# A change to a kernel

A Trainium2 kernel in raw Bass. Each change is traced through the code before it is run; then its result is given, and at the end why.

## The inputs

From the reference program:

~~~python
kernel_name = 'mk_decoder_postln_d1_seqx_r4_8301c0'
~~~

The reference program's inputs, by name, type and shape:

~~~text
x: float32 [2, 1024, 256]
ctx_1024: float32 [2, 77, 256]
mask_SxS2_bf1: bool [1024, 77]
L0_attn_w_qkv: float32 [256, 768]
L0_attn_w_proj: float32 [256, 256]
L0_xattn_Wq: float32 [256, 256]
L0_xattn_bq: float32 [256]
L0_xattn_Wk: float32 [256, 256]
L0_xattn_bk: float32 [256]
L0_xattn_Wv: float32 [256, 256]
L0_xattn_bv: float32 [256]
L0_xattn_Wo: float32 [256, 256]
L0_xattn_bo: float32 [256]
L0_ffn_w1_w: float32 [1024, 256]
L0_ffn_w1_s: float32 [1024]
L0_ffn_w2_w: float32 [1024, 256]
L0_ffn_w2_s: float32 [1024]
L0_ffn_h1_w: float32 [1024, 1024]
L0_ffn_h1_s: float32 [1024]
L0_ffn_h2_w: float32 [1024, 1024]
L0_ffn_h2_s: float32 [1024]
L0_ffn_w3_w: float32 [256, 1024]
L0_ffn_w3_s: float32 [256]
~~~

## The kernel

This version passes the check below. Parts that the changes do not touch are left out, as marked.

~~~python
from contextlib import ExitStack
import numpy as np
import concourse.bass as bass
from concourse import mybir
F32 = mybir.dt.float32
F32R = mybir.dt.float32r
BF16 = mybir.dt.bfloat16
U8 = mybir.dt.uint8
U16 = mybir.dt.uint16
I32 = mybir.dt.int32
ALU = mybir.AluOpType
ACT = mybir.ActivationFunctionType
AXX = mybir.AxisListType.X
P = 128
BATCH, T, D, H, HID, CTX = 2, 1024, 256, 16, 1024, 77
DH = D // H
NT = T // P
KD = D // P
KH = HID // P
NP = H // 2
NG = H // 4
SLOT = 64
MROW = 3 * DH
VW = DH + 1
VROW = H * VW + 16
CP = CTX + 1
CHUNK = 512
NC = T // CHUNK
SCALE = DH ** -0.5
EPS = 1e-5
NEG = -3.0e38
V_LAG = (NT, 5)
CTX_SLOT = (5, 1)
QKBUF = 5
PIECES = 22
# ... lines 36 to 38 left out
CHECK_PARTS = ((0, 7), (7, 14), (14, PIECES))
SCRATCH_PARTS = ((0, 5), (5, 10), (10, 14), (14, 18), (18, PIECES))
UNITS = [(hh, qt, half) for qt in range(NT) for half in range(1 + qt // 4) for hh in (1, 0)]
NU = len(UNITS)
STEPS = [(g, c, kb) for g in range(NG) for c in range(NC) for kb in range(4 * c + 4)]
LAST = len(STEPS)
NS = LAST // NG
CHUNKS = [(g, c) for g, c, kb in STEPS if kb == 0]
CHUNK_END = [1 + max(s for s in range(LAST) if STEPS[s][:2] == gc) for gc in CHUNKS]
def on_diagonal(s):
# ... lines 49 to 86 stand in the diff
            {(0, t): t - NT // 2 for t in range(NT // 2, NT)} | {(1, t): XG * t + X_NORM for t in range(NT)}
    lags = {"yt": (0, 0), "proj": (1, 1), "xt": (3, 3), "q": (4, None)}
    return [(what, k, t) for what, lag in lags.items() for k, t in first if lag[k] is not None and first[k, t] + lag[k] == s]
PER = dict(
# ... lines 91 to 97 stand in the diff
    ln_rstd=2 * NT, ln_done=2 * NT, xt_mm=2 * NT, xt_evac=2 * NT, q_mm=NT, q_add=NT, bo_add=NT, x_lo=NT,
    q_hi=NT, q_lo=NT, xunit_mm=XN, xmax_red=XN, xsub=XN, xturn_mm=XN, xexp_done=XN, xav_done=XN, xy_evac=NT, xy_mm=NT, xy_norm=2 * NT,
# ... lines 100 to 105 left out
Y_BANK, R_BANK = 6, 7
QK_BANKS = ((2, 3), (0, 1))
# ... lines 108 to 114 stand in the diff
F_BANKS = (2, 3, 4, 5)
NORM_BANKS = {"yt": 0, "xt": 0, "proj": 1, "q": 1}
def norm_before(what, k, t):
    uses = [u for name, steps in (("S", S_END), ("X", X_END)) for s in range(steps) for which in (("yt", "proj"), ("xt", "q"))
# ... lines 119 to 122 left out
          for layer, m in [(w, m) for m in range(KH) for w in ("w1", "w2")] + [("h1", m) for m in range(KH)]
          + [("h2", m) for m in range(KH)] + [("w3", i) for i in range(4)]]
# ... lines 125 to 131 stand in the diff
    (0, 0, ("w1", "w2"), ("X", 0, FFN_STEP), ("X", 0, X_END - 1)),
    (0, 0, ("h1",), ("Q", 1, 0), ("Q", 1, 5)),
# ... lines 134 to 139 left out
    (1, 0, ("w1", "w2"), ("X", 1, FFN_STEP), ("X", 1, X_END - 1)),
    (1, 0, ("h1",), ("F", 1, 0), ("F", 1, 7)),
    (1, 0, ("h2",), ("F", 1, 8), ("F", 1, 15)),
    (1, 0, ("w3",), ("F", 1, 16), ("F", 1, 19)),
    (1, 1, ("w1", "w2"), ("F", 1, 20), ("F", 1, 35)),
    (1, 1, ("h1",), ("F", 1, 36), ("F", 1, 43)),
    (1, 1, ("h2",), ("F", 1, 44), ("F", 1, 51)),
    (1, 1, ("w3",), ("F", 1, 52), ("F", 1, 55)),
# ... lines 148 to 163 left out
for _q, _c, _layers, _a, _b in PLAN:
    _a, _b = SLOT_AT[_a], SLOT_AT[_b]
    _work = products_in_order([(n, (layer, m)) for n, (c, layer, m) in enumerate(GROUPS) if c == _c and layer in _layers])
    for _j, (n, i) in enumerate(_work):
        _k = max(_a + _j * (_b - _a + 1) // len(_work), F_DONE.get((_q, n - len(F_BANKS)), -1) + 1)
        F_MM[_k].append((_q, n, i))
        F_START.setdefault((_q, n), _k)
        F_DONE[_q, n] = _k
# ... lines 172 to 175 left out
def ring_uses(n):
    c, layer, m = GROUPS[n]
    pieces = {"w1": [m // 2], "w2": [m // 2], "h1": [PIECE_H[0] + m], "h2": [PIECE_H[1] + m],
              "w3": [PIECE_W3, PIECE_W3 + 1]}[layer]
    return [PIECES * c + i for i in pieces]
# ... lines 181 to 187 stand in the diff
def decoder_layer(nc, a):
    with ExitStack() as ctx:
# ... lines 190 to 211 left out
        low_sums = sb("low_sums", [P, PIECES], F32)
# ... lines 213 to 234 left out
        O_V, O_QK, O_STAGE, O_T = 0, 9216, 25600, 33792
# ... lines 236 to 238 left out
        qk_tok = both("qk_tok", [P, 2, NP, NT, 2 * DH], F32, O_QK)
        x_tok = both("x_tok", [P, NT, D], F32, O_T + 3 * 8192)
        stage = [[at(q, f"stage_{n}", [P, NT * 2, 4, DH], F32R, O_STAGE + 4096 * i) for i, n in enumerate("qk")] for q in range(BATCH)]
# ... lines 242 to 272 left out
        bank_pair = [ctx.enter_context(nc.psum_tensor(f"bank_pair{i}", [P, 2, CHUNK], F32)) for i in range(4)]
        bank = [bank_pair[i // 2][:, i % 2] for i in range(8)]
# ... lines 275 to 282 left out
        S = {n: sem(n) for n in PER}
        for n in "warm_mm check_act check_op flag_mm flag_set".split():
            S[n] = sem(n)
        L = dict(
            a=a, act_raw=act_raw, bank=bank, bank_pair=bank_pair, xprob=xprob, bias_v=bias_v, bias_o=bias_o, bk_t=bk_t, blocks=blocks, bq_t=bq_t, causal_bf=causal_bf,
# ... lines 288 to 290 left out
            minus_half=minus_half, ones=ones, out_done=out_done, prob=prob, qk_tok=qk_tok, xdiff=xdiff, xmax=xmax, xq_f=xq_f, xq_hl=xq_hl, recip=recip,
            resid=resid, resid_f=resid_f, ring=ring, ring_moved=ring_moved, ring_in=ring_in, rope_a=rope_a, rope_b=rope_b, rope_in=rope_in, rstd=rstd,
            scale_w3=scale_w3, scales=scales, scratch_in=scratch_in, set_dve=set_dve, set_pool=set_pool, silu_sb=silu_sb,
            sin_t=sin_t, stage=stage, stats=stats, tok=tok, turned=turned, v_sb=v_sb, var_eps=var_eps, vx=vx, w_in=w_in,
# ... lines 295 to 298 left out
def build_layer(block, L, S):
    a = L["a"]
    bank, ident, tok, turned, stage, prob = (L[k] for k in ("bank", "ident", "tok", "turned", "stage", "prob"))
    x_t, qk_tok, x_tok, v_sb, y_sb, vx = (L[k] for k in ("x_t", "qk_tok", "x_tok", "v_sb", "y_sb", "vx"))
# ... lines 303 to 311 left out
    A_BANK, Y, R = [bank[i] for i in A_BANKS], bank[Y_BANK], bank[R_BANK]
    S_BANK = [bank[i] for i in S_BANKS]
    def wait(eng, q, name, n):
        eng.wait_ge(S[name], PER[name] * q + n)
    def first_sequence_done(eng):
        wait(eng, 0, "x_lo", NT)
    def round_bank(n):
        return Y if n < EARLY and n % 2 else R
# ... lines 320 to 327 stand in the diff
    def score_bank(s, j):
        n = 4 * s + j
        if n >= LATE_SCORE:
            return bank[LATE_S_BANKS[(n - LATE_SCORE) % 4]]
# ... lines 332 to 334 left out
    def norm_bank(what):
        return bank[NORM_BANKS[what]][:, 0:D]
# ... lines 337 to 344 stand in the diff
        return bank[F_BANKS[n % len(F_BANKS)]]
    def ring_tile(r):
# ... lines 347 to 354 left out
    def _(sp):
        def load_tokens(q, i):
            sl = slice(CHUNK * i, CHUNK * (i + 1))
            sp.dma_start(x_t[q][:, :, sl], a["x_t"][q].rearrange("(k p) t -> p k t", p=P)[:, :, sl]).then_inc(S[f"x_t_in{i}"], 16)
        def load_w_qkv(i, sl):
            sp.dma_start(L["w_qkv"][:, :, sl], a["w_qkv"].rearrange("(k p) n -> p k n", p=P)[:, :, sl]).then_inc(L["w_qkv_in"][i], 16)
        def load_context(q):
            sp.dma_start(ctx_t[q][:], a["ctx_t"][q].rearrange("(k p) t -> p k t", p=P)).then_inc(S["ctx_in"], 16)
            for i, n in enumerate(("w_k", "w_v")):
                sp.dma_start(w_kv[q][:, i], a[n].rearrange("(k p) n -> p k n", p=P)).then_inc(S["ctx_in"], 16)
# ... lines 365 to 372 stand in the diff
                    row = SLOT * hh + MROW + r
# ... lines 374 to 380 stand in the diff
                    sp.dma_start(x_tok[q][:], a["x"][q].rearrange("(t p) n -> p t n", p=P)).then_inc(S["x_in"], 16)
                move_rows(q, p)
        def fill_ring(r):
            if r >= RING:
                wait(sp, 0, "f_mm", RING_LAST[r - RING] + 1)
            if RING_MOVED[r]:
                wait(sp, 1, "v_mm", NT)
            sp.dma_start(ring_tile(r)[:], a["scratch"][r % PIECES]).then_inc(ring_in[r % RING], 16)
        def fill_home(n):
            if n == 0:
                wait(sp, 0, "f_mm", len(GROUPS))
            sp.dma_start(home[n][:], a["scratch"][n]).then_inc(home_in, 16)
        def store(q, t):
            wait(sp, q, "o_done", t + 1)
            sp.dma_start(a["out"][q].rearrange("(t p) n -> p t n", p=P)[:, t, :], tok[q][:, t, :]).then_inc(out_done, 16)
        load_tokens(0, 0)
        load_w_qkv(0, slice(0, 2 * D))
        sp.dma_start(L["cos_t"][:], a["cos"]).then_inc(L["rope_in"], 16)
        sp.dma_start(L["sin_t"][:], a["sin"]).then_inc(L["rope_in"], 16)
        load_tokens(0, 1)
        load_w_qkv(1, slice(2 * D, 3 * D))
        sp.dma_start(L["xmask_u8"][:], a["mask"].rearrange("(t p) k -> p t k", p=P)).then_inc(L["mask_in"], 16)
        load_context(0)
        for dst, name in ((L["bias_o"], "bo"), (L["scale_w3"], "s3")):
            sp.dma_start(dst[:], a[name].rearrange("(o n) -> o n", o=1).to_broadcast([P, D])).then_inc(w_in, 16)
        for name in ("w_proj", "w_q", "w_o"):
            sp.dma_start(L[name][:], a[name].rearrange("(k p) n -> p k n", p=P)).then_inc(w_in, 16)
        for dst, name in ((scales, "scales"), (L["bq_t"], "bq_t"), (L["bk_t"], "bk_t"), (L["blocks"], "blocks")):
# ... lines 409 to 418 stand in the diff
        load_tokens(1, 0)
        load_tokens(1, 1)
# ... lines 421 to 423 left out
        for k, (stage_name, q, s) in enumerate(SLOTS):
            for r in RING_FILL[k]:
                fill_ring(r)
            if stage_name == "S":
                attention(1, s)
                if 4 <= s < 4 + PIECES:
# ... lines 430 to 437 left out
        sp.wait_ge(out_done, 16 * NT * BATCH)
    @block.tensor
    def _(pe):
        mm = pe.matmul
        def project_qk(q, t):
# ... lines 443 to 446 left out
            for k in range(KD):
                i = mm(bank[QK_BANKS[q][t % 2]][:], x_t[q][:, k, P * t:P * (t + 1)], L["w_qkv"][:, k, 0:2 * D], start=k == 0, stop=k == KD - 1)
            i.then_inc(S["qk_mm"], 1)
        def project_v(q, t):
# ... lines 451 to 454 left out
            elif V_BANKS[q] == CTX_BANKS[q]:
                wait(pe, q, "ctx_add", 2)
            for k in range(KD):
                i = mm(bank[V_BANKS[q][t % 2]][:, 0:D], x_t[q][:, k, P * t:P * (t + 1)], L["w_qkv"][:, k, 2 * D:3 * D], start=k == 0, stop=k == KD - 1)
            i.then_inc(S["v_mm"], 1)
        def project_ctx(q):
            wait(pe, q, "ctx_in", 64)
            k_bank, v_bank = (bank[i] for i in CTX_BANKS[q])
            for half in range(KD):
                for k in range(KD):
                    m = mm(k_bank[:, P * half:P * half + CTX], w_kv[q][:, 0, k, P * half:P * (half + 1)], ctx_t[q][:, k], start=k == 0, stop=k == KD - 1)
            m.then_inc(S["ctx_mm"], 1)
            for k in range(KD):
# ... lines 468 to 483 stand in the diff
                t = 4 * (i // 2) + j
# ... lines 485 to 495 stand in the diff
            hh, qt, half = UNITS[u]
            k0, k1 = CHUNK * half, min(CHUNK * (half + 1), P * (qt + 1))
            out, r = unit_bank(q, n), slice(SLOT * hh, SLOT * (hh + 1))
            mm(out[:, 0:k1 - k0], qkt(q, p, 0)[r, P * qt:P * (qt + 1)], qkt(q, p, 1)[r, k0:k1], start=True, stop=True).then_inc(S["max_mm"], 1)
        def rows(q, p):
            wait(pe, q, "max_op", 3 * (p + 1))
            out = use_round(q, ("rows", p, 0))
            src = max_split[:, p % 2].rearrange("p h r t -> p (h r t)").bitcast(F32)
            pe.transpose(out[0:32, 0:P], src, ident[:]).then_inc(S["round_mm"], 1)
        def y_turn(q, n):
# ... lines 506 to 509 left out
            m.then_inc(S["round_mm"], 1)
        def score(q, s, j):
# ... lines 512 to 517 left out
            if n == LATE_SCORE:
                wait(pe, q, "max_red", NU * NP)
            if n > LATE_SCORE:
# ... lines 521 to 523 left out
            elif j == 0 and q == 0:
                wait(pe, q, "max_red", 2 * NU)
# ... lines 526 to 530 left out
        def values(q, s):
# ... lines 532 to 534 left out
            if on_diagonal(s):
                wait(pe, q, "select_done", 4 * sum(on_diagonal(i) for i in range(s + 1)))
            n = CHUNKS.index((g, c))
            if s == 0:
                pe.wait_ge(*consumer(q, EARLY - 1))
                pe.wait_ge(*consumer(q, EARLY - 2))
# ... lines 541 to 554 left out
        def y_to_features(q, k, t):
# ... lines 556 to 558 left out
            elif t in (0, NT // 2):
                wait(pe, q, "y_norm", 16 if t else 14)
            if n == 0:
                wait(pe, q, "max_red", NU * NP)
# ... lines 563 to 598 left out
        def x_unit(q, n):
            t, first = n // XG, 2 * (n % XG)
            if n == 0:
# ... lines 602 to 604 left out
                wait(pe, q, "max_red", NU * NP)
# ... lines 606 to 613 left out
            for part, (of_q, of_k) in enumerate(((0, 0), (0, 1), (1, 0))):
                for i in range(2):
                    half, r = (first + i) // 2, slice(SLOT * i, SLOT * (i + 1))
# ... lines 617 to 627 left out
        def x_values(q, n):
            t, first = n // XG, 2 * (n % XG)
            wait(pe, q, "xexp_done", n + 1)
            if n == 0:
                wait(pe, q, "y_evac", 2 * NG)
# ... lines 633 to 639 left out
        def x_y_turn(q, t):
# ... lines 641 to 643 left out
            else:
                wait(pe, q, "y_norm", 4 * NG)
# ... lines 646 to 666 left out
        def f_product(q, n, i, exact):
# ... lines 668 to 679 left out
            if q == 1 and n == i == 0:
                pe.wait_ge(home_in, 16 * PIECES)
# ... lines 682 to 687 left out
            else:
                src = hid[q][int(layer == "h2")]
# ... lines 690 to 693 left out
                if layer == "w3":
                    o = mm(out[:, 0:D], view(src[part][:, k, P * m:P * (m + 1)]), view(tile_w3(f_weights(q, n, k // 4)[:], k), True),
                           start=i == 0, stop=i == last)
                else:
                    o = mm(out[:], view(tile_h(f_weights(q, n, 0)[:], k), True), view(src[part][:, k]), start=i == 0, stop=i == last)
            if i == last:
                o.then_inc(S["f_mm"], 1)
        def f_products(slot, exact, part=0, parts=1):
            if slot is None:
# ... lines 703 to 706 left out
        def projections(q, t, slot=None, exact=True):
            if t < NT:
                project_qk(q, t)
            f_products(slot, exact)
            if t == CTX_SLOT[q]:
                project_ctx(q)
# ... lines 713 to 732 stand in the diff
                if j % 2:
                    f_products(slot, exact, j // 2, 2)
            norm_products(q, "S", s, ("yt", "proj"))
            if 0 <= s - 1 < LAST:
                values(q, s - 1)
            norm_products(q, "S", s, ("xt", "q"))
        def cross_attention(q, s, slot=None, exact=True):
            if s < XN:
                x_unit(q, s)
            norm_products(q, "X", s, ("yt", "proj"))
# ... lines 743 to 749 left out
            norm_products(q, "X", s, ("xt", "q"))
        def from_the_branch(exact):
            for k, (stage_name, q, s) in enumerate(SLOTS):
                if stage_name == "Q":
                    if s == 0:
                        first_sequence_done(pe)
                    projections(q, s, k, exact)
                if stage_name == "S":
                    attention(q, s, k, exact)
                if stage_name == "X":
                    cross_attention(q, s, k, exact)
                if stage_name == "F":
# ... lines 762 to 764 left out
            m = pe.transpose(R[:, P * (i % 4):P * (i % 4 + 1)], ident[:], ident[:])
        m.then_inc(S["warm_mm"], 1)
# ... lines 767 to 774 stand in the diff
        mm(bank[FLAG_BANK][0:1, 0:1], low_max[:], L["ones"][:], start=True, stop=True).then_inc(S["flag_mm"], 1)
# ... lines 776 to 784 left out
                from_the_branch(exact=False)
# ... lines 786 to 793 stand in the diff
                if n == i:
# ... lines 795 to 798 left out
        def v_evac(q, t):
# ... lines 800 to 802 left out
            act.activation(v_sb[q][:, t, 0:H * VW].rearrange("p (h w) -> p h w", w=VW)[:, :, 0:DH],
                           bank[V_BANKS[q][t % 2]][:, 0:D].rearrange("p (h e) -> p h e", e=DH), ACT.Copy).then_inc(S["v_evac"], 1)
        def turn_evac(q, p, i):
# ... lines 806 to 808 left out
            evac_round(q, ("turn", p, i), qkt(q, p, i % 2)[:, c:c + CHUNK], "turn_evac")
        def rows_evac(q, p):
            if p >= 2:
                wait(act, q, f"rows_in{p % 2}", 64 * (p // 2))
            evac_round(q, ("rows", p, 0), max_rows[:, p % 2], "rows_evac", 32, P)
        def exps(q, s, heads):
# ... lines 815 to 818 left out
            for j in heads:
                wait(act, q, "score_mm", 4 * s + j + 1)
# ... lines 821 to 827 stand in the diff
            n = NT * k + t
# ... lines 829 to 831 left out
            else:
                wait(act, q, "score_mm", 4 * NS * (NG - 1))
# ... lines 834 to 858 left out
        def x_y_evac(q, t):
            wait(act, q, "xav_done", XG * (t + 1))
# ... lines 861 to 867 stand in the diff
                c, layer, m = GROUPS[n]
# ... lines 869 to 879 left out
        def projections(q, t):
# ... lines 881 to 894 stand in the diff
            for n in range(2 * NG):
                if CHUNK_END[n] == s and not BY_VECTOR[n]:
                    y_evac(q, n)
            for n in range(PIECES):
                if q == 0 and check_step(n) == s:
                    check_piece(n)
            norm_evacs(q, s)
        def cross_attention(q, s):
            for what, k, t in norm_stages("X", s):
# ... lines 904 to 909 left out
            for what, k, t in norm_stages("X", s):
# ... lines 911 to 913 left out
                    q_hi(q, t)
# ... lines 915 to 921 stand in the diff
            cross_attention(0, s)
        for k in range(END_SLOT):
            f_work(k)
            stage_name, q, s = SLOTS[k] if k < len(SLOTS) else ("F", 1, 0)
            if stage_name == "Q":
                projections(q, s)
            if stage_name == "S":
                attention(q, s)
            if stage_name == "X":
                cross_attention(q, s)
    @block.vector
    def _(dve):
        tt = dve.tensor_tensor
        def rope(q, t):
            wait(dve, q, "qk_mm", t + 1)
            if t >= 2:
                wait(dve, q, "rope_add", t - 1)
            x = bank[QK_BANKS[q][t % 2]][:].rearrange("p (h e) -> p h e", e=DH)
            ra, rb = (r[q][t % 2][:].rearrange("p (h e) -> p h e", e=DH) for r in (L["rope_a"], L["rope_b"]))
            cos, sin = (L[n][:, t].unsqueeze(1).to_broadcast([P, 2 * H, DH]) for n in ("cos_t", "sin_t"))
            h = DH // 2
            tt(ra, x, cos, ALU.mult).then_inc(S["rope_mul"], 1)
            tt(rb[:, :, 0:h], x[:, :, h:DH], sin[:, :, 0:h], ALU.mult).then_inc(S["rope_mul"], 1)
            tt(rb[:, :, h:DH], x[:, :, 0:h], sin[:, :, h:DH], ALU.mult).then_inc(S["rope_mul"], 1)
        def ctx_add(q):
            wait(dve, q, "ctx_in", 64)
            wait(dve, q, "ctx_mm", 1)
            k_bank, v_bank = (bank[i] for i in CTX_BANKS[q])
            tt(kx_f[q][:], k_bank[:, 0:KD * P].rearrange("p (a n) -> p a n", a=KD)[:, :, 0:CTX],
               L["bk_t"][:].unsqueeze(2).to_broadcast([P, KD, CTX]), ALU.add).then_inc(S["ctx_add"], 1)
            wait(dve, q, "ctx_mm", 2)
            tt(vx[0:CTX, 0:H * VW].rearrange("p (h w) -> p h w", w=VW)[:, :, 0:DH],
               v_bank[0:CTX, 0:D].rearrange("p (h e) -> p h e", e=DH),
               L["bias_v"][q][0:CTX].rearrange("p (h e) -> p h e", e=DH), ALU.add).then_inc(S["ctx_add"], 1)
            wait(dve, q, "ctx_add", 1)
# ... lines 957 to 978 stand in the diff
            wait(dve, q, "max_mm", n + 1)
            left = P * (qt + 1) - CHUNK * half
            out = unit_bank(q, n)
            dst = max_raw[:, p % 2, hh, half, qt:qt + 1]
            if left > CHUNK:
                dve.tensor_reduce(dst, out[:], AXX, ALU.max).then_inc(S["max_red"], 1)
            else:
                dve.tensor_tensor_reduce(out=out[:, 0:left], in0=out[:, 0:left], in1=L["causal_bf"][:, CHUNK - left:CHUNK],
# ... lines 987 to 1001 stand in the diff
            if n:
                wait(dve, q, "y_norm", 2 * n)
            dve.reciprocal(rc, y[:, :, :, DH:DH + 1]).then_inc(S["y_norm"], 1)
            wait(dve, q, "y_norm", 2 * n + 1)
            out = tok[q][:, 4 * c:4 * c + 4, 4 * DH * g:4 * DH * (g + 1)].rearrange("p i (j e) -> p i j e", e=DH)
            tt(out, y[:, :, :, 0:DH], rc.to_broadcast([P, 4, 4, DH]), ALU.mult).then_inc(S["y_norm"], 1)
        def x_y_norm(q, t):
            wait(dve, q, "xy_mm", t + 1)
            y = R[:].rearrange("p (h e) -> p h e", h=H)
            rc = recip[:].unsqueeze(2)
            if t:
                wait(dve, q, "xy_norm", 2 * t)
            else:
                wait(dve, q, "y_norm", 4 * NG)
            dve.reciprocal(rc, y[:, :, DH:DH + 1]).then_inc(S["xy_norm"], 1)
            wait(dve, q, "xy_norm", 2 * t + 1)
            tt(tok[q][:, t].rearrange("p (h e) -> p h e", e=DH), y[:, :, 0:DH], rc.to_broadcast([P, H, DH]), ALU.mult).then_inc(S["xy_norm"], 1)
# ... lines 1019 to 1023 left out
        def ln_finish(q, n, xr):
            dve.wait_ge(S["ln_rstd"], n + 1)
            dve.wait_ge(S["ln_aggr"], n + 1)
            dve.tensor_scalar(tok[q][:, n % NT], xr, mean_var[0][:, n % 2, 0:1], rstd[0][:, n % 2], ALU.subtract, ALU.mult).then_inc(S["ln_done"], 1)
        def residual(q, k, t):
# ... lines 1029 to 1039 left out
            else:
                tt(resid[q][t % 2][:], norm_bank("proj"), x_tok[q][:, t], ALU.add).then_inc(S["ln_add"], 1)
            ln_stats(n, resid[q][t % 2][:])
        def q_add(q, t):
            wait(dve, q, "q_mm", t + 1)
            tt(xq_f[q][:, :, P * t:P * (t + 1)], norm_bank("q").rearrange("p (a n) -> p a n", a=KD),
               L["bq_t"][:].unsqueeze(2).to_broadcast([P, KD, P]), ALU.add).then_inc(S["q_add"], 1)
        def x_softmax(q, n):
            src = x_units[:, :, 0:4 * CP].rearrange("p i (j k) -> p i j k", k=CP)[:, :, :, 0:CTX]
            wait(dve, q, "xunit_mm", n + 1)
            dve.tensor_reduce(xmax[:, n % 2], src, AXX, ALU.max).then_inc(S["xmax_red"], 1)
# ... lines 1051 to 1053 left out
            tt(xdiff[q][n % 3][:, :, :, 0:CTX], src, xmax[:, n % 2].unsqueeze(3).to_broadcast([P, 2, 4, CTX]), ALU.subtract).then_inc(S["xsub"], 1)
        def input_lo(q, t):
            wait(dve, q, "xt_evac", NT + t + 1)
            sl = slice(P * t, P * (t + 1))
            tt(x_hl[q][1][:, :, sl], norm_bank("xt").rearrange("p (k n) -> p k n", k=KD),
               x_hl[q][0][:, :, sl].bitcast(F32), ALU.subtract).then_inc(S["x_lo"], 1)
        def norm_work(q, stage_name, s, which=("proj", "rest")):
# ... lines 1061 to 1074 left out
        def out_stats(q, t, src):
# ... lines 1076 to 1078 left out
            tt(xr[:], src, L["scale_w3"][:], ALU.mult).then_inc(S["o_mul"], 1)
            dve.wait_ge(S["o_mul"], n + 1)
            tt(xr[:], xr[:], tok[q][:, t], ALU.add).then_inc(S["o_add"], 1)
# ... lines 1082 to 1085 left out
        def out_finish(q, t):
# ... lines 1087 to 1089 left out
            dve.tensor_scalar(tok[q][:, t], resid_f[q][t % 2][:], mean_var[1][:, t % 2, 0:1], rstd[1][:, t % 2], ALU.subtract, ALU.mult).then_inc(S["o_done"], 1)
# ... lines 1091 to 1118 left out
        def mask_bias():
            dve.wait_ge(L["mask_in"], 16)
            dve.wait_ge(set_dve, 1)
            dve.tensor_scalar(L["xmask_bias"][:, :, 0:CTX], L["xmask_u8"][:], 1.0, -NEG, ALU.subtract, ALU.mult).then_inc(set_dve, 1)
# ... lines 1123 to 1126 left out
        def projections(q, t):
            if t < NT:
                rope(q, t)
            if t == CTX_SLOT[q] + 1:
# ... lines 1131 to 1144 stand in the diff
                    y_norm(q, n)
                if CHUNK_END[n] == s and BY_VECTOR[n]:
                    y_evac(q, n)
            if q == 0 and s == MASK_STEP:
                mask_bias()
            if q == 0 and s == LAST:
                dve.wait_ge(S["check_act"], PIECES)
                dve.tensor_reduce(low_max[:], low_sums[:], AXX, ALU.max).then_inc(S["check_op"], 1)
                dve.wait_ge(S["check_op"], 1)
                dve.tensor_scalar(low_max[:], low_max[:], 1.0, None, ALU.min).then_inc(S["check_op"], 1)
            norm_work(q, "S", s, ("proj",))
            norm_finish(q, "S", s)
            norm_work(q, "S", s, ("rest",))
        def cross_attention(q, s):
            if s < XN:
                x_softmax(q, s)
            norm_finish(q, "X", s)
            norm_work(q, "X", s, ("proj",))
            if s >= XY and (s - XY) % XG == 0 and (s - XY) // XG < NT:
                x_y_norm(q, (s - XY) // XG)
            norm_work(q, "X", s, ("rest",))
# ... lines 1166 to 1174 stand in the diff
        for s in range(FFN_STEP):
            cross_attention(0, s)
        for k in range(END_SLOT):
            f_work(k)
            stage_name, q, s = SLOTS[k] if k < len(SLOTS) else ("F", 1, 0)
            if stage_name == "Q":
                projections(q, s)
            if stage_name == "S":
                attention(q, s)
            if stage_name == "X":
                cross_attention(q, s)
    @block.gpsimd
    def _(pool):
        pt = pool.tensor_tensor
        def fill(q):
            pool.memset(v_sb[q][:], 1.0).then_inc(S["filled"], 1)
            pool.memset(stage[q][0][:, :, 3].bitcast(F32), 0.0).then_inc(S["filled"], 1)
            pool.memset(stage[q][1][:, :, 3].bitcast(F32), -1.0).then_inc(S["filled"], 1)
        def rope_add(q, t):
            wait(pool, q, "rope_mul", 3 * (t + 1))
# ... lines 1195 to 1205 stand in the diff
            for j in range(4):
                wait(pool, q, "exp_done", 4 * s + j + 1)
                pr = prob[q][4 * (s % 2) + j][:, 0:P]
                pool.affine_select(out=pr, in_=pr, compare_op=ALU.is_ge, fill=0.0, base=0,
                                   pattern=[[1, P]], channel_multiplier=-1).then_inc(S["select_done"], 1)
        def split_max(q, p):
# ... lines 1212 to 1218 stand in the diff
        def ln_rstd(n):
            pool.wait_ge(S["ln_aggr"], n + 1)
# ... lines 1221 to 1224 left out
            pt(rstd[0][:, n % 2], var_eps[0][:, n % 2], L["minus_half"][:], ALU.pow).then_inc(S["ln_rstd"], 1)
        def out_rstd(n):
# ... lines 1227 to 1231 left out
            pt(rstd[1][:, n % 2], var_eps[1][:, n % 2], L["minus_half"][:], ALU.pow).then_inc(S["o_rstd"], 1)
        def f_work(slot):
            for q, n in F_AFTER[slot]:
# ... lines 1235 to 1237 left out
                elif layer != "w1":
                    r = 24 * c + 8 * LAYER_NUMBER[layer] + m
                    dst = hid[q][int(layer == "h1")]
                    wait(pool, q, "f_hi", r + 1)
                    pt(dst[1][:, m], act_raw[q][r % 3][:], dst[0][:, m].bitcast(F32), ALU.subtract).then_inc(S["f_lo"], 1)
        def context_blocks(q):
            wait(pool, q, "ctx_split", 2)
            pool.wait_ge(w_in, 16 * 9)
            for part in range(2):
                for half in range(KD):
                    pt(kx_blocks[part][:, half, :, 0:CTX], kx_hl[q][part][:, half].bitcast(F32).unsqueeze(1).to_broadcast([P, 4, CTX]),
                       L["blocks"][:].unsqueeze(2).to_broadcast([P, 4, CTX]), ALU.mult).then_inc(S["ctx_blocks"], 1)
        def projections(q, t):
            if t < NT:
                rope_add(q, t)
# ... lines 1253 to 1265 stand in the diff
            for what, k, t in norm_stages(stage_name, s):
                if what == "q":
                    wait(pool, q, "q_hi", t + 1)
                    sl = slice(P * t, P * (t + 1))
                    pt(xq_hl[q][1][:, :, sl], xq_f[q][:, :, sl], xq_hl[q][0][:, :, sl].bitcast(F32), ALU.subtract).then_inc(S["q_lo"], 1)
                if what == "proj":
                    ln_rstd(2 * NT * q + NT * k + t)
            for what, k, t in norm_stages(stage_name, s - 1):
                if what == "proj" and k == 0:
                    wait(pool, q, "ln_done", t + 1)
                    pt(x_tok[q][:, t], tok[q][:, t], L["bias_o"][:], ALU.add).then_inc(S["bo_add"], 1)
        def cross_attention(q, s):
            norm_work(q, "X", s)
# ... lines 1279 to 1289 left out
                               pattern=[[-1, P]], channel_multiplier=1).then_inc(set_pool, 1)
        last = L["causal_bf"][:, CHUNK - P:CHUNK]
# ... lines 1292 to 1300 stand in the diff
        for s in range(FFN_STEP):
            cross_attention(0, s)
        for k in range(END_SLOT):
            f_work(k)
            stage_name, q, s = SLOTS[k] if k < len(SLOTS) else ("F", 1, 0)
            if stage_name == "Q":
                projections(q, s)
            if stage_name == "S":
                attention(q, s)
            if stage_name == "X":
                cross_attention(q, s)
def rope_tables():
    half = DH // 2
    theta = (np.float32(1.0) / np.float32(10000.0) ** (np.arange(half, dtype=np.float32) / np.float32(half))).astype(np.float32)
# ... lines 1315 to 1317 left out
    sin[:, :half] *= -1
    return [np.ascontiguousarray(t.reshape(NT, P, DH).transpose(1, 0, 2)) for t in (cos, sin)]
# ... lines 1320 to 1324 left out
def kernel(**inputs):
# ... lines 1326 to 1330 left out
    arrays = {
# ... lines 1332 to 1337 left out
        "scales": np.stack([g[f"L0_ffn_{n}_s"].reshape(KH, P).T for n in ("w1", "w2", "h1", "h2")], axis=1),
        "blocks": (np.arange(P)[:, None] // DH % 4 == np.arange(4)).astype(np.float32),
# ... lines 1340 to 1352 left out
~~~

## The check

Each version is built for the chip and then run in the instruction-level simulator with its race detector on. The run must end, and the outputs must be finite and agree with the reference within bounds. A version can fail by a data race, a semaphore race, a deadlock, NaN or inf, wrong values, a read of memory that it has not written, or a refusal by the build. The simulator fills memory that was never written with NaN and refuses most reads of bytes that still belong to an earlier tile. The race detector takes semaphore waits and drains, with what follows from them, as order. Queue order serves between TensorE's matmuls and transposes, except in the row-tile case below; on another engine it does not order a compute instruction's write after an earlier compute instruction's read, whatever the distance. It also counts as data races, when nothing orders them, two engines on one PSUM bank and 32-partition quadrant, reads included; two matmuls from different row tiles of one tiling mode into one bank and quadrant; and two Pool instructions in which different Q7 cores both read or both write the same 16 partitions, the cores being counted from each operand's start partition. A wait on an engine's compute instruction covers its earlier compute instructions. Most reads of SBUF or PSUM bytes last written under another tensor's name are refused, padding included.

## Change 1, to the kernel above

~~~diff
--- before.py
+++ after.py
@@ -49,38 +49,51 @@
     return STEPS[s][2] >= 4 * STEPS[s][1]
 def pair_base(p):
     return NS * (p // 2) - (7 if p % 2 == 0 else 1)
-def stage_step(p):
-    return pair_base(p) - 13
-def turn_step(p, i):
+FIRST_STEP = (-11, pair_base(0) - 13)
+Q_STEP = FIRST_STEP[0] - (NT + V_LAG[0])
+STAGES = [[(Q_STEP + 4, 0, 0), (Q_STEP + 7, 1, 0), (Q_STEP + 9, 0, 1), (Q_STEP + 14, 1, 1)] +
+          [(pair_base(p) - 13, p, None) for p in range(2, NP)], [(pair_base(p) - 13, p, None) for p in range(NP)]]
+def stage_done(q, p, half):
+    return 2 * (1 + max(n for n, (s, pair, h) in enumerate(STAGES[q]) if pair == p and h in (half, None)))
+def turn_step(q, p, i):
+    if q == 0 and p < 2:
+        return ((Q_STEP + 6, Q_STEP + 6, Q_STEP + 12, Q_STEP + 13), (Q_STEP + 9, Q_STEP + 9, -11, -10))[p][i]
     return pair_base(p) - 12 + i
-def max_step(p, u):
+def max_step(q, p, u):
+    if q == 0 and p < 2:
+        return Q_STEP + 7 + 3 * p + u // 4 if u < 8 else -11 + 4 * p + (u - 8) // 4
     return pair_base(p) - 8 + u // 4
-def rows_step(p):
-    return pair_base(p) - 2
+def rows_step(q, p):
+    return max_step(q, p, NU - 1) + 1
 def y_step(n):
     return CHUNK_END[n] + 1
-FIRST_STEP = stage_step(0)
 FINAL_STEP = y_step(2 * NG - 1)
+UNIT_AT = [{pu: n for n, pu in enumerate(sorted(((p, u) for p in range(NP) for u in range(NU)), key=lambda pu: (max_step(q, *pu), pu)))}
+           for q in range(BATCH)]
 def check_step(n):
-    return FIRST_STEP + 4 + n * (-FIRST_STEP - 4) // PIECES
+    return FIRST_STEP[0] + n // 2
 MASK_STEP = LAST - NS // 2
 NORM_STEP = y_step(2 * NG - 2) + 1
 S_END = FINAL_STEP + 1
-ROUNDS = []
-for _s in range(FIRST_STEP, FINAL_STEP + 1):
-    ROUNDS += [("turn", p, i) for p in range(NP) for i in range(4) if turn_step(p, i) == _s]
-    ROUNDS += [("rows", p, 0) for p in range(NP) if rows_step(p) == _s]
-    ROUNDS += [("y", n, 0) for n in range(2 * NG) if y_step(n) == _s]
-    if _s == 0:
-        EARLY = len(ROUNDS)
-ROUND_AT = {r: n for n, r in enumerate(ROUNDS)}
+ROUNDS = [[], []]
+for _q in range(BATCH):
+    for _s in range(Q_STEP, FINAL_STEP + 1):
+        ROUNDS[_q] += [("turn", p, i) for p in range(NP) for i in range(4) if turn_step(_q, p, i) == _s]
+        ROUNDS[_q] += [("rows", p, 0) for p in range(NP) if rows_step(_q, p) == _s]
+        ROUNDS[_q] += [("y", n, 0) for n in range(2 * NG) if y_step(n) == _s]
+        if _s == 0:
+            EARLY = len(ROUNDS[_q])
+ROUND_AT = [{r: n for n, r in enumerate(rounds)} for rounds in ROUNDS]
+assert ROUNDS[0][EARLY:] == ROUNDS[1][EARLY:]
+def turns_done(q, p, i):
+    return sum(r[0] == "turn" for r in ROUNDS[q][:ROUND_AT[q]["turn", p, i] + 1])
 XG = NG // 2
 XN = NT * XG
 XTURN, XVALUES, XY = 1, 2, 2 * XG
 X_NORM = XY + 1
 FFN_STEP = XN + 1
 X_END = XG * (NT - 1) + X_NORM + 4
-LATE_SCORE = 4 * (1 + max(max_step(p, u) for p in range(NP) for u in range(NU)))
+LATE_SCORE = 4 * (1 + max(max_step(0, p, u) for p in range(NP) for u in range(NU)))
 BY_VECTOR = [4 * end > LATE_SCORE for end in CHUNK_END]
 def norm_stages(stage, s):
     first = {(0, t): NORM_STEP + t for t in range(NT // 2)} if stage == "S" else \
@@ -91,7 +104,7 @@
     x_t_in0=16, x_t_in1=16, ctx_in=64, x_in=16, rows_in0=64 * NG, rows_in1=64 * NG,
     filled=3, qk_mm=NT, v_mm=NT, rope_mul=3 * NT, rope_add=NT, v_evac=NT,
     ctx_mm=2, ctx_add=2, ctx_split=2, ctx_blocks=4,
-    stage_hi=2 * NP, stage_lo=2 * NP, round_mm=len(ROUNDS), turn_evac=4 * NP, rows_evac=NP, y_norm=4 * NG,
+    stage_hi=2 * len(STAGES[0]), stage_lo=2 * len(STAGES[0]), round_mm=len(ROUNDS[0]), turn_evac=4 * NP, rows_evac=NP, y_norm=4 * NG,
     max_mm=NU * NP, max_red=NU * NP, max_op=3 * NP, score_mm=4 * LAST, exp_done=4 * LAST,
     select_done=4 * sum(on_diagonal(s) for s in range(LAST)), av_done=LAST, y_evac=2 * NG,
     yt_mm=2 * NT, yt_evac=2 * NT, proj_mm=2 * NT, ln_add=2 * NT, ln_stats=2 * NT, ln_aggr=2 * NT, ln_eps=2 * NT,
@@ -108,7 +121,8 @@
 V_BANKS = ((4, 5), (6, 7))
 CTX_BANKS = ((0, 1), (6, 7))
 FLAG_BANK = 5
-FIRST_UNITS = (2 * NU, sum(max_step(p, u) < 0 for p in range(NP) for u in range(NU)))
+Q_UNITS = 16
+FIRST_UNITS = (2 * NU, sum(max_step(1, p, u) < 0 for p in range(NP) for u in range(NU)))
 SHARED = (6, 2)
 assert LATE_SCORE % len(S_BANKS) == 0
 XUNIT_PAIR, XTURN_PAIR = 1, 2
@@ -125,7 +139,7 @@
 PER_CHUNK = len(GROUPS) // NC
 ALONE = 56
 SLOTS = [("X", 0, s) for s in range(FFN_STEP, X_END)] + [("Q", 1, t) for t in range(NT + V_LAG[1])] + \
-        [("S", 1, s) for s in range(FIRST_STEP, S_END)] + [("X", 1, s) for s in range(X_END)] + [("F", 1, j) for j in range(ALONE)]
+        [("S", 1, s) for s in range(FIRST_STEP[1], S_END)] + [("X", 1, s) for s in range(X_END)] + [("F", 1, j) for j in range(ALONE)]
 SLOT_AT = {slot: n for n, slot in enumerate(SLOTS)}
 END_SLOT = len(SLOTS) + 4
 PLAN = [
@@ -181,7 +195,7 @@
 RING_LAST = [max(n for n in range(len(GROUPS)) if r in ring_uses(n)) for r in range(NC * PIECES)]
 RING_SLOT = [0 if r < RING else F_DONE[0, RING_LAST[r - RING]] + 1 for r in range(NC * PIECES)]
 RING_FILL = [[r for r in range(RING, NC * PIECES) if RING_SLOT[r] == k] for k in range(END_SLOT)]
-MOVED = SLOT_AT["S", 1, FIRST_STEP]
+MOVED = SLOT_AT["S", 1, FIRST_STEP[1]]
 RING_MOVED = [r % RING >= 2 and RING_SLOT[r] >= MOVED for r in range(NC * PIECES)]
 RING_LEFT = max(RING_LAST[r] for r in range(NC * PIECES) if r % RING >= 2 and not RING_MOVED[r])
 assert all(RING_SLOT[r] <= F_START[0, n] for n in range(len(GROUPS)) for r in ring_uses(n))
@@ -320,8 +334,12 @@
     def qkt(q, p, which):
         return turned[q][p % QKBUF][which]
     def unit_bank(q, n):
+        if q == 0 and n < Q_UNITS:
+            return bank[n % 2]
         return bank[n % SHARED[q]] if n < FIRST_UNITS[q] else A_BANK[n % len(A_BANKS)]
     def units_ahead(q, n):
+        if q == 0 and n < Q_UNITS + SHARED[0]:
+            return 2 if n < Q_UNITS else 4
         if n < FIRST_UNITS[q]:
             return SHARED[q]
         return 2 if q and n < FIRST_UNITS[q] + 2 else len(A_BANKS)
@@ -337,8 +355,8 @@
     def v_window(v, h):
         return v[:, VW * h:VW * h + 32]
     def consumer(q, n):
-        kind = ROUNDS[n][0]
-        count = sum(r[0] == kind for r in ROUNDS[:n + 1])
+        kind = ROUNDS[q][n][0]
+        count = sum(r[0] == kind for r in ROUNDS[q][:n + 1])
         name = {"turn": "turn_evac", "rows": "rows_evac", "y": "y_norm"}[kind]
         return S[name], PER[name] * q + count * (2 if kind == "y" else 1)
     def f_bank(n):
@@ -365,8 +383,8 @@
             sp.dma_start(L["bias_v"][q][:], a["bv"].rearrange("(o n) -> o n", o=1).to_broadcast([P, D])).then_inc(S["ctx_in"], 16)
         def move_rows(q, p):
             wait(sp, q, "rows_evac", p + 1)
-            wait(sp, q, "turn_evac", 4 * p + 4)
-            wait(sp, q, "max_mm", NU * (p + 1))
+            wait(sp, q, "turn_evac", turns_done(q, p, 3))
+            wait(sp, q, "max_mm", UNIT_AT[q][p, NU - 1] + 1)
             for hh in range(2):
                 for r in range(2):
                     q0 = 16 * hh + 8 * r
@@ -374,7 +392,7 @@
                     sp.dma_start(qkt(q, p, 0)[row:row + 1, :].bitcast(F32), max_rows[q0:q0 + 8, p % 2, :].bitcast(F32)).then_inc(S[f"rows_in{p % 2}"], 16)
         def attention(q, s):
             for p in range(NP):
-                if rows_step(p) != s:
+                if rows_step(q, p) != s:
                     continue
                 if p == 6:
                     wait(sp, q, "score_mm", 4 * NS * 2)
@@ -409,10 +427,10 @@
             sp.dma_start(dst[:], a[name]).then_inc(w_in, 16)
         for part, (i, j) in enumerate(CHECK_PARTS):
             sp.dma_start(checked[:, i:j], a["w_ffn"][i:j].rearrange("i p n -> p i n")).then_inc(L["check_in"][part], 16)
-        for s in range(FIRST_STEP, S_END):
+        for s in range(FIRST_STEP[0], S_END):
             attention(0, s)
             for n, (i, j) in enumerate(SCRATCH_PARTS):
-                if s == rows_step(2 + n):
+                if s == rows_step(0, 2 + n):
                     sp.dma_start(a["scratch"][i:j], a["w_ffn"][i:j]).then_inc(L["scratch_in"], 16)
         sp.wait_ge(S["check_act"], PIECES)
         sp.wait_ge(L["scratch_in"], 16 * len(SCRATCH_PARTS))
@@ -468,16 +486,16 @@
                 m = mm(v_bank[0:CTX, 0:D], ctx_t[q][:, k], w_kv[q][:, 1, k], start=k == 0, stop=k == KD - 1)
             m.then_inc(S["ctx_mm"], 1)
         def use_round(q, key):
-            n = ROUND_AT[key]
+            n = ROUND_AT[q][key]
             if n >= 1 and n >= EARLY:
                 pe.wait_ge(*consumer(q, n - 1))
             if 2 <= n <= EARLY:
                 pe.wait_ge(*consumer(q, n - 2))
             return round_bank(n)
         def turn(q, p, i):
-            if i == 0:
-                wait(pe, q, "stage_hi", 2 * (p + 1))
-                wait(pe, q, "stage_lo", 2 * (p + 1))
+            if i % 2 == 0:
+                wait(pe, q, "stage_hi", stage_done(q, p, i // 2))
+                wait(pe, q, "stage_lo", stage_done(q, p, i // 2))
             out = use_round(q, ("turn", p, i))
             st = stage[q][i % 2][:].bitcast(F32)
             for j in range(4):
@@ -485,11 +503,13 @@
                 m = pe.transpose(out[:, P * j:P * (j + 1)], st[:, 2 * t:2 * t + 2].rearrange("p h a e -> p (h a e)"), ident[:])
             m.then_inc(S["round_mm"], 1)
         def max_unit(q, p, u):
-            n = NU * p + u
+            n = UNIT_AT[q][p, u]
+            if n == 0:
+                wait(pe, q, "ctx_add", 2)
             if u == 0:
-                wait(pe, q, "turn_evac", 4 * p + 2)
+                wait(pe, q, "turn_evac", turns_done(q, p, 1))
             if UNITS[u][1] == 4 and UNITS[u - 1][1] == 3:
-                wait(pe, q, "turn_evac", 4 * (p + 1))
+                wait(pe, q, "turn_evac", turns_done(q, p, 3))
             ahead = units_ahead(q, n)
             if n >= ahead:
                 wait(pe, q, "max_red", n - ahead + 1)
@@ -713,20 +733,20 @@
             if t >= V_LAG[q]:
                 project_v(q, t - V_LAG[q])
         def attention(q, s, slot=None, exact=True):
-            if s == FIRST_STEP:
+            if s == FIRST_STEP[q]:
                 wait(pe, q, "v_evac", NT)
                 wait(pe, q, "rope_mul", 3 * NT)
                 wait(pe, q, "ctx_add", 2)
-            units = [(p, u) for p in range(NP) for u in range(NU) if max_step(p, u) == s]
+            units = [(p, u) for p in range(NP) for u in range(NU) if max_step(q, p, u) == s]
             for j in range(4):
                 if 0 <= s < LAST:
                     score(q, s, j)
                 for unit in units[j:j + 1]:
                     max_unit(q, *unit)
-                for kind, i, k in ROUNDS:
-                    if kind == "turn" and j == 1 and turn_step(i, k) == s:
+                for kind, i, k in ROUNDS[q]:
+                    if kind == "turn" and j == 1 and turn_step(q, i, k) == s:
                         turn(q, i, k)
-                    if kind == "rows" and j == 1 and rows_step(i) == s:
+                    if kind == "rows" and j == 1 and rows_step(q, i) == s:
                         rows(q, i)
                     if kind == "y" and j == 3 and y_step(i) == s:
                         y_turn(q, i)
@@ -767,8 +787,9 @@
         pe.wait_ge(L["w_qkv_in"][0], 16)
         for t in range(NT + V_LAG[0]):
             projections(0, t)
+            attention(0, Q_STEP + t)
         pe.wait_ge(w_in, 16 * 9)
-        for s in range(FIRST_STEP, S_END):
+        for s in range(FIRST_STEP[0], S_END):
             attention(0, s)
         pe.wait_ge(S["check_op"], 2)
         wait(pe, 0, "exp_done", 4 * LAST)
@@ -786,8 +807,8 @@
     @block.scalar
     def _(act):
         def evac_round(q, key, out, name, rows=P, columns=CHUNK):
-            wait(act, q, "round_mm", ROUND_AT[key] + 1)
-            src = round_bank(ROUND_AT[key])[0:rows, 0:columns]
+            wait(act, q, "round_mm", ROUND_AT[q][key] + 1)
+            src = round_bank(ROUND_AT[q][key])[0:rows, 0:columns]
             act.activation(out, src, ACT.Copy).then_inc(S[name], 1)
         def check_piece(n):
             for part, (i, j) in enumerate(CHECK_PARTS):
@@ -821,7 +842,7 @@
                 act.activation(prob[q][4 * (s % 2) + j][:, 0:n], score_bank(s, j)[:, 0:n], ACT.Exp, scale=SCALE).then_inc(S["exp_done"], 1)
         def y_evac(q, n):
             if n:
-                wait(act, q, "round_mm", ROUND_AT[("y", n - 1, 0)] + 1)
+                wait(act, q, "round_mm", ROUND_AT[q][("y", n - 1, 0)] + 1)
             wait(act, q, "av_done", CHUNK_END[n])
             act.activation(y_sb[q][:], Y[:], ACT.Copy).then_inc(S["y_evac"], 1)
         def yt_evac(q, k, t):
@@ -861,7 +882,7 @@
             if t:
                 wait(act, q, "xy_mm", t)
             else:
-                wait(act, q, "round_mm", len(ROUNDS))
+                wait(act, q, "round_mm", len(ROUNDS[q]))
             act.activation(y_sb[q][:], Y[:], ACT.Copy).then_inc(S["xy_evac"], 1)
         def f_work(slot):
             for q, n in F_AFTER[slot]:
@@ -881,14 +902,14 @@
             if 0 <= t - V_LAG[q] < NT:
                 v_evac(q, t - V_LAG[q])
         def attention(q, s):
-            if s == FIRST_STEP:
+            if s == FIRST_STEP[q]:
                 wait(act, q, "rope_add", NT)
             if 0 <= s < LAST:
                 exps(q, s, (0, 1))
-            for kind, i, j in ROUNDS:
-                if kind == "turn" and turn_step(i, j) == s:
+            for kind, i, j in ROUNDS[q]:
+                if kind == "turn" and turn_step(q, i, j) == s:
                     turn_evac(q, i, j)
-                if kind == "rows" and rows_step(i) == s:
+                if kind == "rows" and rows_step(q, i) == s:
                     rows_evac(q, i)
             if 0 <= s < LAST:
                 exps(q, s, (2, 3))
@@ -915,7 +936,8 @@
         act.wait_ge(set_pool, 11)
         for t in range(NT + V_LAG[0]):
             projections(0, t)
-        for s in range(FIRST_STEP, S_END):
+            attention(0, Q_STEP + t)
+        for s in range(FIRST_STEP[0], S_END):
             attention(0, s)
         act.wait_ge(S["check_act"], PIECES)
         for s in range(FFN_STEP):
@@ -957,22 +979,24 @@
             dve.tensor_copy(kx_hl[q][0][:], kx_f[q][:]).then_inc(S["ctx_split"], 1)
             wait(dve, q, "ctx_split", 1)
             tt(kx_hl[q][1][:], kx_f[q][:], kx_hl[q][0][:].bitcast(F32), ALU.subtract).then_inc(S["ctx_split"], 1)
-        def stage_hi(q, p):
+        def stage_hi(q, n):
+            step, p, half = STAGES[q][n]
+            t0, t1 = (0, NT) if half is None else (NT // 2 * half, NT // 2 * (half + 1))
             if p == 0:
-                wait(dve, q, "rope_add", NT)
+                wait(dve, q, "rope_add", t1)
                 wait(dve, q, "filled", 3)
             else:
-                wait(dve, q, "round_mm", ROUND_AT[("turn", p - 1, 3)] + 1)
+                wait(dve, q, "round_mm", ROUND_AT[q][("turn", p - 1, 3 if half is None else 2 * half + 1)] + 1)
             for i in range(2):
-                src = qk_tok[q][:, i, p].rearrange("p t (h e) -> p (t h) e", h=2).unsqueeze(2).to_broadcast([P, 2 * NT, 2, DH])
-                dst = stage[q][i][:, :, 0:3 if i else 2:2 if i else 1]
+                src = qk_tok[q][:, i, p, t0:t1].rearrange("p t (h e) -> p (t h) e", h=2).unsqueeze(2).to_broadcast([P, 2 * (t1 - t0), 2, DH])
+                dst = stage[q][i][:, 2 * t0:2 * t1, 0:3 if i else 2:2 if i else 1]
                 dve.tensor_copy(dst, src).then_inc(S["stage_hi"], 1)
             for i in range(2) if p == 0 else ():
-                wait(dve, q, "stage_hi", i + 1)
-                src = qk_tok[q][:, i, p].rearrange("p t (h e) -> p (t h) e", h=2)
-                tt(stage[q][i][:, :, 1 if i else 2], src, stage[q][i][:, :, 0].bitcast(F32), ALU.subtract).then_inc(S["stage_lo"], 1)
+                wait(dve, q, "stage_hi", 2 * n + i + 1)
+                src = qk_tok[q][:, i, p, t0:t1].rearrange("p t (h e) -> p (t h) e", h=2)
+                tt(stage[q][i][:, 2 * t0:2 * t1, 1 if i else 2], src, stage[q][i][:, 2 * t0:2 * t1, 0].bitcast(F32), ALU.subtract).then_inc(S["stage_lo"], 1)
         def reduce_unit(q, p, u):
-            n = NU * p + u
+            n = UNIT_AT[q][p, u]
             hh, qt, half = UNITS[u]
             if u == 0 and p >= 2:
                 wait(dve, q, "max_op", 3 * (p - 1))
@@ -987,15 +1011,15 @@
                                          scale=1.0, scalar=NEG, op0=ALU.add, op1=ALU.max, accum_out=dst).then_inc(S["max_red"], 1)
         def join_max(q, p):
             raw_max = max_raw[:, p % 2]
-            wait(dve, q, "max_red", NU * (p + 1))
+            wait(dve, q, "max_red", UNIT_AT[q][p, NU - 1] + 1)
             tt(raw_max[:, :, 0, 4:NT], raw_max[:, :, 0, 4:NT], raw_max[:, :, 1, 4:NT], ALU.max).then_inc(S["max_op"], 1)
         def y_evac(q, n):
-            wait(dve, q, "round_mm", ROUND_AT[("y", n - 1, 0)] + 1)
+            wait(dve, q, "round_mm", ROUND_AT[q][("y", n - 1, 0)] + 1)
             wait(dve, q, "y_evac", n)
             wait(dve, q, "av_done", CHUNK_END[n])
             dve.tensor_copy(y_sb[q][:], Y[:]).then_inc(S["y_evac"], 1)
         def y_norm(q, n):
-            wait(dve, q, "round_mm", ROUND_AT[("y", n, 0)] + 1)
+            wait(dve, q, "round_mm", ROUND_AT[q][("y", n, 0)] + 1)
             g, c = CHUNKS[n]
             y = R[:].rearrange("p (i j e) -> p i j e", i=4, j=4)
             rc = recip[:].rearrange("p (i j o) -> p i j o", i=4, j=4)
@@ -1131,14 +1155,14 @@
                 dve.wait_ge(w_in, 16 * 9)
                 ctx_add(q)
         def attention(q, s):
-            for p in range(NP):
-                if stage_step(p) == s:
-                    stage_hi(q, p)
+            for n, (step, p, half) in enumerate(STAGES[q]):
+                if step == s:
+                    stage_hi(q, n)
             for p in range(NP):
                 for u in range(NU):
-                    if max_step(p, u) == s:
+                    if max_step(q, p, u) == s:
                         reduce_unit(q, p, u)
-                if max_step(p, NU - 1) == s:
+                if max_step(q, p, NU - 1) == s:
                     join_max(q, p)
             for n in range(2 * NG):
                 if y_step(n) == s:
@@ -1166,9 +1190,11 @@
         dve.memset(L["xmask_bias"][:], 0.0).then_inc(set_dve, 1)
         dve.wait_ge(L["rope_in"], 16 * 2)
         dve.wait_ge(set_pool, 11)
-        for t in range(NT):
-            projections(0, t)
-        for s in range(FIRST_STEP, S_END):
+        for t in range(NT + V_LAG[0]):
+            if t < NT:
+                projections(0, t)
+            attention(0, Q_STEP + t)
+        for s in range(FIRST_STEP[0], S_END):
             attention(0, s)
         dve.wait_ge(S["flag_mm"], 1)
         dve.tensor_copy(low_any[:], bank[FLAG_BANK][0:1, 0:1]).then_inc(S["flag_set"], 1)
@@ -1195,11 +1221,13 @@
             out = qk_tok[q][:, :, :, t].rearrange("p a b e -> p (a b) e")
             ra, rb = (r[q][t % 2][:].rearrange("p (a e) -> p a e", a=2 * NP) for r in (L["rope_a"], L["rope_b"]))
             pt(out, ra, rb, ALU.add).then_inc(S["rope_add"], 1)
-        def stage_lo(q, p):
+        def stage_lo(q, n):
+            step, p, half = STAGES[q][n]
+            t0, t1 = (0, NT) if half is None else (NT // 2 * half, NT // 2 * (half + 1))
             for i in range(2):
-                wait(pool, q, "stage_hi", 2 * p + i + 1)
-                src = qk_tok[q][:, i, p].rearrange("p t (h e) -> p (t h) e", h=2)
-                pt(stage[q][i][:, :, 1 if i else 2], src, stage[q][i][:, :, 0].bitcast(F32), ALU.subtract).then_inc(S["stage_lo"], 1)
+                wait(pool, q, "stage_hi", 2 * n + i + 1)
+                src = qk_tok[q][:, i, p, t0:t1].rearrange("p t (h e) -> p (t h) e", h=2)
+                pt(stage[q][i][:, 2 * t0:2 * t1, 1 if i else 2], src, stage[q][i][:, 2 * t0:2 * t1, 0].bitcast(F32), ALU.subtract).then_inc(S["stage_lo"], 1)
         def select(q, s):
             if not on_diagonal(s):
                 return
@@ -1212,7 +1240,7 @@
             raw_max, sp = max_raw[:, p % 2], max_split[:, p % 2]
             wait(pool, q, "max_op", 3 * p + 1)
             if p >= 2:
-                wait(pool, q, "round_mm", ROUND_AT[("rows", p - 2, 0)] + 1)
+                wait(pool, q, "round_mm", ROUND_AT[q][("rows", p - 2, 0)] + 1)
             pool.tensor_copy(sp[:, :, 0], raw_max[:, :, 0]).then_inc(S["max_op"], 1)
             wait(pool, q, "max_op", 3 * p + 2)
             pt(sp[:, :, 1], raw_max[:, :, 0], sp[:, :, 0].bitcast(F32), ALU.subtract).then_inc(S["max_op"], 1)
@@ -1253,13 +1281,13 @@
             if t == NT:
                 context_blocks(q)
         def attention(q, s):
-            for p in range(1, NP):
-                if stage_step(p) == s:
-                    stage_lo(q, p)
+            for n, (step, p, half) in enumerate(STAGES[q]):
+                if step == s and p:
+                    stage_lo(q, n)
             if 0 <= s < LAST:
                 select(q, s)
             for p in range(NP):
-                if max_step(p, NU - 1) == s:
+                if max_step(q, p, NU - 1) == s:
                     split_max(q, p)
             norm_work(q, "S", s)
         def norm_work(q, stage_name, s):
@@ -1292,9 +1320,11 @@
         pool.affine_select(out=last, in_=last, compare_op=ALU.is_ge, fill=NEG, base=0,
                            pattern=[[-1, P]], channel_multiplier=1).then_inc(set_pool, 1)
         fill(0)
-        for t in range(NT + 1):
-            projections(0, t)
-        for s in range(FIRST_STEP, S_END):
+        for t in range(NT + V_LAG[0]):
+            if t <= NT:
+                projections(0, t)
+            attention(0, Q_STEP + t)
+        for s in range(FIRST_STEP[0], S_END):
             attention(0, s)
         pool.wait_ge(S["check_act"], PIECES)
         fill(1)
~~~

### Trace

1. The hunks, in order.
- Schedule: `FIRST_STEP` becomes a pair, `Q_STEP`, `STAGES`, `stage_done` and `UNIT_AT` appear; the step functions take `q`; `ROUNDS` is per sequence.
- `PER`: `stage_hi` and `stage_lo` become `2 * len(STAGES[0])`, `round_mm` `len(ROUNDS[0])`.
- `unit_bank`/`units_ahead`: the first 16 units of sequence 0 use PSUM banks 0 and 1.
- SP: new waits on `turn_evac` and `max_mm`.
- PE: turn waits per half, `max_unit` numbering, and attention steps inside the projection loop.
- Act, DVE, Pool: the same interleaving; `stage_hi`/`stage_lo` work on token halves of `stage`.

2. Constants. A group has 4 + 8 score steps, so NS = 12 and LAST = 48. `pair_base` gives -7, -1, 5, 11, ... `FIRST_STEP` = (-11, -20), `Q_STEP` = -11 - 16 = -27. Projection trip t runs step -27 + t, so trips 0..15 are steps -27..-12.
`STAGES[0]` is n=0 (-23, pair 0, half 0), n=1 (-20, pair 1, half 0), n=2 (-18, pair 0, half 1), n=3 (-13, pair 1, half 1), then pair 2 at -8 and so on: 10 entries, `PER` 20. `STAGES[1]` has 8 entries, 16 increments above base 20, which is consistent.

3. Units. NU = 24. Pair 0 runs u 0..7 at -20, -19 and u 8..23 at -11..-8; pair 1 runs u 0..7 at -17, -16 and u 8..23 at -7..-4. `UNIT_AT[0]` is therefore 0..7, 16..31 for pair 0 and 8..15, 32..47 for pair 1. No step has more than four units, so `units[j:j + 1]` over four j drops none.
`join_max` waits for `UNIT_AT[q][p, NU - 1] + 1`: 32 for pair 0, which covers n=31. This count holds.

4. Do the early units collide in PSUM? They use banks 0, 1; `QK_BANKS[0]` is (2, 3), `V_BANKS[0]` (4, 5), rounds 6 and 7. The context product also uses 0, 1, at PE trip 5. Unit 0 at trip 7 has `wait(pe, q, "ctx_add", 2)`, the DVE reads of those banks at trip 6.
At the change-over, n=16 goes to 16 % 6 = 4, n=17 to 5, after `wait(pe, q, "v_evac", NT)` at step -11. n=18 goes to bank 0, last used by n=14, and `ahead` = 4 waits for `max_red` 15. n=19 waits for 16 and reuses bank 1 of n=15. n=20 and 21 take banks 2 and 3 behind `rope_mul` 24. n=22 waits for 17 and reuses bank 4. No conflict.

5. Can the interleaving deadlock? Stage n=0 at DVE trip 4 waits for `rope_add` 4, produced by Pool trips 0..3. PE turns (0, 0) and (0, 1) at trip 6 wait for `stage_done(0, 0, 0)` = 2. Stage n=1 at DVE trip 7 waits for `round_mm` 2, those two turns. Stage n=2 at trip 9 waits for `rope_add` 8, from Pool trip 7. Stage n=3 at trip 14 waits for the fourth turn of pair 0, PE trip 13. Every producer lies in an earlier or equal trip ahead of its consumer; no cycle among the printed lines.

6. Write-after-read on `stage`: n=1 overwrites tiles 0:8 of the second axis after `round_mm` 2, that is, after both half-0 transposes of pair 0. n=2 writes 8:16, which nothing has staged earlier. The two slices are disjoint, and the hi and lo columns tile 0..2 of the third axis. Closed.

7. Who increments `stage_lo`? For pair 0, DVE: `for i in range(2) if p == 0 else ():`. For other pairs, Pool: `if step == s and p: stage_lo(q, n)`. Formerly the single pair-0 DVE stage came before every Pool one. Now the order by number is n=0 DVE, n=1 Pool, n=2 DVE, n=3 Pool.
The wait for pair 1, half 0 is in `turn(0, 1, 0)` at step -18: `stage_done(0, 1, 0)` = 2 * (1 + 1) = 4, so `stage_lo >= 4`. The intended increments 3 and 4 are Pool's n=1. Could DVE's n=2 supply them instead?

8. DVE side for n=2: `wait(dve, q, "rope_add", t1)` with t1 = 8, `filled` 3, two copies, then `wait(dve, q, "stage_hi", 2 * n + i + 1)` = 5 and 6, both DVE's own increments. None of these names Pool's n=1 result.
`rope_add` 8 is Pool's increment of trip 7, but in that trip Pool calls `projections(0, t)` first and `attention(0, Q_STEP + t)` second. `rope_add(0, 7)` therefore precedes `stage_lo(0, 1)` in Pool's queue, and waiting on it does not cover the later work.

9. Is there an indirect order? Between n=1's hi copies and n=2, DVE runs `reduce_unit` for pair 0, u 0..7, waiting on `max_mm` 1..8. Those products need pair 0's evacuated turns and `ctx_add`, all independent of Pool's n=1 lo. The first units needing pair 1 are at -17, behind n=2 at -18 in DVE order; no `join_max` runs yet. The left-out lines of `reduce_unit` include the printed condition `if u == 0 and p >= 2`, which does not apply to pair 0. DVE trip 8 has no projection, and trip 9 does stage n=2. No path exists.

10. Consequence: with the counter at 2 after n=0, DVE's two n=2 increments can take it to 4 while Pool's n=1 subtractions are pending, or one of each can. `turn(0, 1, 0)` also waits for `stage_hi` 4, but that comes from DVE's n=1 copies alone. So the wait of 4 can be met by different increments, and PE could transpose `stage` lo columns still holding pair 0's remainder. This is a semaphore race, with a data race on `stage` as its effect. Queue order does not order DVE against Pool.

11. The other halves: n=3's hi waits for `round_mm` of `turn(0, 0, 3)`, and PE's earlier `turn(0, 0, 2)` waits for `stage_lo` 6, the full total of n=0..2, so later Pool stages are ordered. For sequence 1, n=0 is the only DVE stage and n=1's hi follows its turns; that order holds.

12. `rows` for sequence 0 at -7 and -3 precede score step 0; `check_step` runs -11..-1, 22 pieces. The address aliasing of `turned` against `x_t` lies in left-out lines and is not judged.

13. Ranking: the shared `stage_lo` counter fails first, at the wait of 4 on step -18, and it is missing on the dependency graph whatever the timing. The likely report is a semaphore race; an unordered PE read against Pool's write is the alternative label. Banks, counts and deadlock checks came out clean.

Verdict before the run: it fails with a semaphore race (chance of passing: 6 in 100).

### Result

The version failed with a semaphore race.

~~~text
SemaphoreRace: DVE (I-12925) increments semaphore 134:stage_lo from 4 to 5 and is not ordered after PE (I-592)'s wait for it >= 4, which can be met by Pool (I-15153) (incremented it to 3), Pool (I-15155) (incremented it to 4) and also by Pool (I-15153) (incremented it to 3) and this update: on hardware the wait may pass after either.
~~~

## Trying a fix

Steps 7 to 10 found this. PE (I-592) is the wait for `stage_lo` 4 in `turn(0, 1, 0)`; Pool's increments to 3 and 4 are stage n=1, and DVE (I-12925), from 4 to 5, is n=2's first subtraction. DVE must wait for n=1's lo work before it.

~~~diff
--- before.py
+++ after.py
@@ -992,4 +992,6 @@
                 dst = stage[q][i][:, 2 * t0:2 * t1, 0:3 if i else 2:2 if i else 1]
                 dve.tensor_copy(dst, src).then_inc(S["stage_hi"], 1)
+            if p == 0 and n:
+                wait(dve, q, "stage_lo", 2 * n)
             for i in range(2) if p == 0 else ():
                 wait(dve, q, "stage_hi", 2 * n + i + 1)
~~~

The new wait, `stage_lo` 4 at n=2 only, puts DVE's fifth and sixth increments after the two that PE counts. Pool's n=1 needs only `stage_hi` 4, from DVE trip 7, and `rope_add` of the same trip, so no cycle arises. Counts stay unchanged. Pool's n=3 is already behind PE's wait for 6. What remains is a fault hidden by this one, most likely where early turned tiles share addresses in left-out lines. Chance of passing: 77 in 100.

The patched version passed the check.

The run confirms that the added wait removes the report and deadlocks nothing; no chip ran it. It cures the fault and gives up the overlap of DVE's n=2 subtractions, and of the DVE work queued behind them, with Pool's n=1. "DVE must wait" is too strong: Pool could make the n=2 subtractions. "DVE's fifth and sixth increments" are the counter's fifth and sixth, DVE's third and fourth. The aliasing risk in the forecast was a guess at left-out lines.

## Why change 1 failed

The deciding rule comes from the message: a wait for a count needs one set of increments that can meet it, so a further increment has to be ordered after the wait or after those it counted.

The old kernel had one stage per sequence whose low parts DVE made: pair 1's high copies waited for pair 0's last turn, itself behind that stage's `stage_lo`.

A chip could be harmed (not run): if Pool's second n=1 subtraction is late, `turn(0, 1, 1)`, which has no `stage_lo` wait of its own, reads `stage[0][1]` with pair 0's low part.

The trace in hindsight. The verdict before the run was right. Steps 7 to 10 decided it: the wait of 4, the two producers and the missing path all recount correctly. The message confirms the mix of one Pool and one DVE increment; step 10's other mix, both from DVE, is not named there.
Step 1 is loose in two places: SP's waits on `turn_evac` and `max_mm` stood before and only their counts changed, and `y_step` and `check_step` do not take `q`. Neither bears on the verdict.
Step 9 is wrong in "The left-out lines of `reduce_unit` include the printed condition": that condition is printed, and the conclusion drawn from it stands.
Step 10's data race on `stage` is an effect that the message does not name; the patched version, which orders n=2's subtractions behind n=1's, passed without one. Step 12 left the aliasing of `turned` unjudged because lines are left out; the patched version's pass settles it for the checker only.

To carry over. When more than one engine increments a semaphore, check for each wait for a count that every increment it does not count is ordered after the wait, or after the increments that it counts.
